# A change to a kernel

A Trainium2 kernel in Tile for eight cores. Each change is traced through the code before it is run; then its result is given, and at the end why.

## The inputs

From the reference program:

~~~python
kernel_name = 'mk_adj_resnorm_d4_adj_r2_0f46ea'
~~~

The reference program's inputs, by name, type and shape, before any split over the cores:

~~~text
x: bfloat16 [32, 256, 128]
adj: bfloat16 [256, 256]
L0_gnn_bias_in: bfloat16 [256, 128]
L0_gnn_bias_out: bfloat16 [256, 128]
L0_gnn_gate_w_in: bfloat16 [128, 1]
L0_gnn_gate_b_in: bfloat16 [256, 1]
L0_gnn_gate_w_out: bfloat16 [128, 1]
L0_gnn_gate_b_out: bfloat16 [256, 1]
L0_gnn_loop_gate: bfloat16 [128, 1]
L1_gnn_W1: bfloat16 [256, 128]
L1_gnn_b1: bfloat16 [256]
L1_gnn_g1: bfloat16 [256]
L1_gnn_be1: bfloat16 [256]
L1_gnn_W2: bfloat16 [128, 256]
L1_gnn_b2: bfloat16 [128]
L1_gnn_g2: bfloat16 [128]
L1_gnn_be2: bfloat16 [128]
L2_gnn_W: bfloat16 [128, 128]
L2_gnn_a: bfloat16 [256, 1]
L3_gnn_Wg0: bfloat16 [128, 128]
L3_gnn_bg0: bfloat16 [128]
L3_gnn_Wg1: bfloat16 [128, 128]
L3_gnn_bg1: bfloat16 [128]
L3_gnn_Wih: bfloat16 [4, 512, 128]
L3_gnn_Whh: bfloat16 [4, 512, 128]
L3_gnn_bih: bfloat16 [4, 512]
L3_gnn_bhh: bfloat16 [4, 512]
~~~

## The kernel

This version passes the check below.

~~~python
import numpy as np
import ml_dtypes
import concourse.bass as bass
import concourse.tile as tile
from concourse import mybir
from concourse.libnrt import ArmIdentity
from concourse.replica_groups import get_dma_mask_from_physical
F32 = mybir.dt.float32
BF = mybir.dt.bfloat16
ACTF = mybir.ActivationFunctionType
ALU = mybir.AluOpType
AX = mybir.AxisListType
P = 128
B, N, D = 4, 256, 128
EPS = 1e-5
NEG = -1.0e30
GROUPS = [list(range(8))]
def input_shard_spec():
    return {"x": (("core_a", "core_b", "hbm"), None, None)}
def _sel_consts():
    out = np.zeros((40, 6), np.float32)
    for r in range(8):
        for k, col in enumerate((0, 2, 1, 3, 3)):
            out[r * 5 + k, col] = 1.0 / 8
        for k, w in enumerate((0.5, 0.5, 0.5 / 512, 0.5)):
            out[r * 4 + k, 4 + k % 2] = w / 8
    return out
def kernel(tc, ins, outs):
    nc = tc.nc
    out = outs[0][:, :, :]
    ins = {k: v[tuple(slice(None) for _ in v.shape)] for k, v in ins.items()}
    V, S, T, G = nc.vector, nc.scalar, nc.tensor, nc.gpsimd
    mm = T.matmul
    id_dram = nc.inline_tensor(np.eye(P, dtype=np.float32).astype(ml_dtypes.bfloat16), name="eye")
    sel_dram = nc.inline_tensor(_sel_consts(), name="sel")
    with tc.sbuf_pool(name="const", bufs=1) as cp, tc.sbuf_pool(name="work", bufs=2) as wp:
        def ct(shape, dt, name):
            return cp.tile(shape, dt, name=name)
        x_sb = ct([P, B, 2, D], BF, "x_sb")
        ident_t = ct([P, P], BF, "ident")
        ident = ident_t[:]
        adj_sb = ct([P, 2, N], BF, "adj_sb")
        gw = ct([P, 3], BF, "gw")
        gb = ct([P, 3, 2], BF, "gb")
        bio = ct([P, 2, 2, D], BF, "bio")
        ones = ct([P, 512], BF, "ones")
        for h, q in enumerate((nc.sync, nc.scalar)):
            q.dma_start(out=x_sb[:, 2 * h : 2 * h + 2].rearrange("p b c d -> p b (c d)"), in_=ins["x"][2 * h : 2 * h + 2].rearrange("b (p c) d -> p b (c d)", c=2))
        nc.gpsimd.dma_start(out=ident, in_=id_dram[:, :])
        nc.sync.dma_start(out=adj_sb[:].rearrange("p c m -> p (c m)"), in_=ins["adj"].rearrange("(p c) m -> p (c m)", c=2))
        S.preload_act_table_set("natural_log_exp_and_others")
        V.memset(gb[:], 0.0)
        V.memset(ones[:], 1.0)
        lb = ct([P, 16, D], BF, "lb")
        V.memset(lb[:], 0.0)
        mean_t = ct([P, P], BF, "meanm")
        meanm = mean_t[:]
        V.memset(meanm, 1.0 / P)
        epst = ct([P, 3], F32, "epst")
        V.memset(epst[:, 0:1], EPS)
        V.memset(epst[:, 1:2], 1.0)
        V.memset(epst[:, 2:3], (EPS / D) ** 0.5)
        eps_c, one_c = epst[:, 0:1], epst[:, 1:2]
        mhalf = ct([P, 8], F32, "mhalf")
        V.memset(mhalf[:], -0.5)
        for k, io in enumerate(("in", "out")):
            nc.gpsimd.dma_start(out=gb[:, k, :], in_=ins["L0_gnn_gate_b_" + io].rearrange("(p c) o -> p (c o)", c=2))
        for k, nm in enumerate(("L0_gnn_gate_w_in", "L0_gnn_gate_w_out", "L0_gnn_loop_gate")):
            (nc.sync if k == 1 else nc.scalar).dma_start(out=gw[:, k : k + 1], in_=ins[nm])
        for k, io in ((1, "out"), (0, "in")):
            nc.sync.dma_start(out=bio[:, k].rearrange("p c d -> p (c d)"), in_=ins["L0_gnn_bias_" + io].rearrange("(p c) d -> p (c d)", c=2))
        w1 = ct([P, 2, D], BF, "w1")
        nc.sync.dma_start(out=w1[:], in_=ins["L1_gnn_W1"].rearrange("(k h) d -> h k d", k=2))
        w2 = ct([P, 2, P], BF, "w2")
        nc.sync.dma_start(out=w2[:].rearrange("o k h -> o (k h)"), in_=ins["L1_gnn_W2"])
        sel = ct([40, 6], F32, "sel")
        nc.gpsimd.dma_start(out=sel[:], in_=sel_dram[:, :])
        prm = ct([8, P], BF, "prm")
        nc.gpsimd.dma_start(out=prm[0:2, :], in_=ins["L2_gnn_a"].rearrange("(k d) o -> k (d o)", k=2))
        nc.gpsimd.dma_start(out=prm[2:4, :], in_=ins["L1_gnn_g1"].rearrange("(k d) -> k d", k=2))
        nc.sync.dma_start(out=prm[4:6, :], in_=ins["L1_gnn_be1"].rearrange("(k d) -> k d", k=2))
        nc.sync.dma_start(out=prm[6:7, :], in_=ins["L1_gnn_g2"].rearrange("(k d) -> k d", k=1))
        nc.sync.dma_start(out=prm[7:8, :], in_=ins["L1_gnn_be2"].rearrange("(k d) -> k d", k=1))
        wl2 = ct([P, D], BF, "wl2")
        nc.sync.dma_start(out=wl2[:], in_=ins["L2_gnn_W"])
        wih = ct([P, 16, D], BF, "wih")
        whh = ct([P, 16, D], BF, "whh")
        for w, nm in ((wih, "L3_gnn_Wih"), (whh, "L3_gnn_Whh")):
            nc.sync.dma_start(out=w[:], in_=ins[nm].rearrange("l (g h) d -> h (l g) d", g=4))
        wg = ct([P, 2, D], BF, "wg")
        bg = ct([P, 2, D], BF, "bg")
        for k in range(2):
            nc.sync.dma_start(out=wg[:, k], in_=ins[f"L3_gnn_Wg{k}"])
            nc.sync.dma_start(out=bg[:, k], in_=ins[f"L3_gnn_bg{k}"].rearrange("(k d) -> k d", k=1).to_broadcast([P, D]))
        for k, nm in enumerate(("L3_gnn_bih", "L3_gnn_bhh")):
            nc.sync.dma_start(out=lb[k : k + 1].rearrange("k l d -> k (l d)"), in_=ins[nm].rearrange("(k l) d -> k (l d)", k=1))
        cenm_t = ct([P, P], BF, "cenm")
        cenm = cenm_t[:]
        V.tensor_scalar(cenm, ident, -1.0 / P, None, ALU.add)
        identf_t = ct([P, P], F32, "identf")
        identf = identf_t[:]
        V.tensor_copy(identf, ident)
        cenmf_t = ct([P, P], F32, "cenmf")
        cenmf = cenmf_t[:]
        V.tensor_scalar(cenmf, ident, -1.0 / P, None, ALU.add)
        sel4, sel2 = sel[0:40, 0:4], sel[0:32, 4:6]
        every1 = ct([40, P], F32, "every1")
        every2 = ct([32, P], F32, "every2")
        def rsqrt(dst, src, shift):
            S.activation(dst, src, ACTF.Ln, bias=shift)
            S.activation(dst, dst, ACTF.Exp, scale=-0.5)
        fl = lambda t: t.rearrange("d b c p -> d (b c p)")
        GR = range(2)
        ET = mybir.EngineType
        order = tc.manual_schedule(engines={ET.PE, ET.Activation, ET.DVE, ET.Pool})
        order.__enter__()
        BANK = 2048
        taken = []
        with tc.psum_pool(name="pp1", bufs=7) as pp:
            def pst(dt=F32, cols=512):
                taken.append(len(taken) % 7)
                return pp.tile([P, cols], dt, tag="ps", name="ps", bufs=7, offset=0)
            def warm(n, cols=512):
                pt = pp.tile([P, 512], F32, tag="warm", name="warm", bufs=1, offset=7 * BANK)
                for i in range(n):
                    mm(pt[:, 0:cols], lhsT=ones[:, 0:P], rhs=ones[:, 0:cols], start=True, stop=True)
            def allreduce(rows, k, every, sel, fill):
                ps = pst()
                for i, (stat, rhs) in enumerate(rows):
                    mm(ps[:k, 0:P], lhsT=stat, rhs=rhs, start=(i == 0), stop=(i == len(rows) - 1))
                row = wp.tile([k, P], F32, name=f"strow{k}")
                V.tensor_copy(row[:], ps[:k, 0:P])
                with tc.collective(replica_groups=GROUPS, shared_outs=[every[:]], sems=1) as cc:
                    (recv,) = cc.sems
                    inc = cc.remote_dma_broadcast_einops(every[:], row[:], remote_sem=recv, repeat="R k c -> S (R k) c")
                    fill()
                    cc.wait_inc(recv, inc, acquire=[every[:]])
                ps2 = pst()
                mm(ps2[:, 0 : sel.shape[1]], lhsT=every[:], rhs=sel, start=True, stop=True)
                return ps2
            warm(5)
            dneg = wp.tile([P, 2, P], BF, name="dneg")
            for c in range(2):
                V.scalar_tensor_tensor(dneg[:, c, :], adj_sb[:, c, c::2], -1.0, ident, ALU.mult, ALU.mult)
            xT = ct([P, B, 2, P], BF, "xT")
            for h in range(2):
                px = pst(BF, 512)
                px4 = px[:].rearrange("d (b c p) -> d b c p", b=2, c=2)
                for b in range(2):
                    for c in range(2):
                        T.transpose(px4[:, b, c, :], x_sb[:, 2 * h + b, c, :], ident)
                (V.tensor_copy if h else S.copy)(xT[:, 2 * h : 2 * h + 2].rearrange("d b c p -> d (b c p)"), px[:])
            pa = pst(BF, 512)
            pa4 = pa[:].rearrange("q (cm cn p) -> q cm cn p", cm=2, cn=2)
            for cm in range(2):
                for cn in range(2):
                    T.transpose(pa4[:, cm, cn, :], adj_sb[:, cn, cm::2], ident)
            pg = pst()
            pg4 = pg[:, 0:24].rearrange("p (k b c) -> p k b c", k=3, b=B)
            for b in range(B):
                mm(pg4[:, :, b, :], lhsT=ident, rhs=gb[:], start=(b == 0), stop=False)
            for b in range(B):
                for c in range(2):
                    mm(pg4[:, :, b, c], lhsT=xT[:, b, c, :], rhs=gw[:], start=False, stop=(b == B - 1 and c == 1))
            gt = wp.tile([P, 3, B, 2], F32, name="gt")
            gtf = gt[:].rearrange("p k b c -> p (k b c)")
            S.activation(gtf, pg[:, 0:24], ACTF.Exp, scale=-1.0)
            adjT = ct([P, 2, 2, P], BF, "adjT")
            V.tensor_copy(adjT[:].rearrange("q a b p -> q (a b p)"), pa[:])
            adj4 = adjT[:].rearrange("q a b p -> q (a b) p")
            adjf = [adjT[:, cm].rearrange("q c p -> q (c p)") for cm in range(2)]
            eye2 = ident.unsqueeze(1).to_broadcast([P, 2, P])
            pd = pst()
            for cm in range(2):
                mm(pd[:, 0:N].rearrange("q (c p) -> q p c", c=2), lhsT=ones[:, 0:P], rhs=adj_sb[:, cm, :].rearrange("q (p c) -> q p c", c=2), start=(cm == 0), stop=False)
            for cm in range(2):
                mm(pd[:, 0:N], lhsT=ones[:, 0:P], rhs=adjf[cm], start=False, stop=False)
            mm(pd[:, 0:N], lhsT=ones[:, 0:P], rhs=dneg[:].rearrange("q c p -> q (c p)"), start=False, stop=False)
            for c in range(2):
                for cm in range(2):
                    mm(pd[:, N + c : N + c + 1], lhsT=adj_sb[:, cm, c::2], rhs=ones[:, 0:1], start=False, stop=False)
                for cm in range(2):
                    mm(pd[:, N + c : N + c + 1], lhsT=adjT[:, cm, c, :], rhs=ones[:, 0:1], start=False, stop=False)
                mm(pd[:, N + c : N + c + 1], lhsT=dneg[:, c, :], rhs=ones[:, 0:1], start=False, stop=(c == 1))
            pys = []
            for c in range(2):
                py = pst()
                for cm in range(2):
                    mm(py[:].rearrange("p (b d) -> p b d", b=B), lhsT=adjT[:, cm, c, :], rhs=x_sb[:, :, cm, :], start=(cm == 0), stop=(cm == 1))
                pys.append(py)
            gs = wp.tile([P, 4, B, 2], F32, name="gs")
            V.tensor_scalar(gtf, gtf, 1.0, None, ALU.add)
            V.reciprocal(gs[:, 0:3].rearrange("p k b c -> p (k b c)"), gtf)
            V.tensor_tensor(out=gs[:, 3], in0=gs[:, 0], in1=gs[:, 1], op=ALU.add)
            an = wp.tile([P, 2, 2, P], BF, name="an")
            for cm in range(2):
                G.tensor_copy(an[:, cm, 1 - cm, :], adjT[:, cm, 1 - cm, :])
            dinv = ct([P, 2 * P + 2], F32, "dinv")
            dinv3 = dinv[:, 0:N].rearrange("q (c p) -> q c p", c=2)
            def gate(k, c):
                return gs[:, k, :, c : c + 1].to_broadcast([P, B, D])
            tt = [[wp.tile([P, B, D], BF, name=f"t{k}") for k in range(4)] for c in range(2)]
            pms = [pst() for c in range(2)]
            pw = pst(BF, 512)
            w12T = ct([P, 4, P], BF, "w12T")
            for c in range(2):
                t1, t2, t3, t4 = tt[c]
                G.tensor_tensor(out=t4[:], in0=bio[:, 1, c : c + 1, :].to_broadcast([P, B, D]), in1=gate(1, c), op=ALU.mult)
                for b in range(B):
                    S.activation(t2[:, b, :], x_sb[:, b, c, :], ACTF.Copy, scale=gs[:, 2, b, c : c + 1])
                if c == 1:
                    rsqrt(dinv[:], pd[:, 0 : N + 2], one_c)
                (G if c else V).tensor_tensor(out=t3[:], in0=bio[:, 0, c : c + 1, :].to_broadcast([P, B, D]), in1=gate(0, c), op=ALU.mult)
                V.tensor_tensor(out=t1[:], in0=pys[c][:].rearrange("p (b d) -> p b d", b=B), in1=gate(3, c), op=ALU.mult)
                for i, t in enumerate((t4, t1, t2, t3) if c else (t3, t4, t2, t1)):
                    mm(pms[c][:], lhsT=ident, rhs=t[:].rearrange("p b d -> p (b d)"), start=(i == 0), stop=(i == 3))
                if c == 0:
                    for k in range(2):
                        T.transpose(pw[:, k * P : (k + 1) * P], w1[:, k, :], ident)
                        T.transpose(pw[:, (2 + k) * P : (3 + k) * P], w2[:, k, :], ident)
            warm(4)
            pprm = pst(BF, 512)
            T.transpose(pprm[:, 0:8], prm[:], ident[0:8, 0:8])
            T.transpose(pprm[:, P : 2 * P], wl2[:], ident)
            prmF = ct([P, 8], F32, "prmF")
            wa = ct([P, 2], BF, "wa")
            prmT = wp.tile([P, 2], BF, name="prmT")
            wl2T = wp.tile([P, P], BF, name="wl2T")
            S.copy(w12T[:].rearrange("q k p -> q (k p)"), pw[:])
            G.tensor_tensor(out=an[:].rearrange("q a b p -> q (a b) p")[:, 0::3, :], in0=adj4[:, 0::3, :], in1=eye2, op=ALU.add)
            ahat = ct([P, 2, 2, P], BF, "ahat")
            anD = wp.tile([P, 2, 2, P], F32, name="anD")
            ars = ct([P, 2], F32, "ars")
            arsb = ct([P, 2], BF, "arsb")
            for cm in range(2):
                G.tensor_tensor(out=anD[:, cm], in0=an[:, cm], in1=dinv3, op=ALU.mult)
            def scale_rows(cm):
                S.activation(ahat[:, cm].rearrange("q c p -> q (c p)"), anD[:, cm].rearrange("q c p -> q (c p)"), ACTF.Copy, scale=dinv[:, N + cm : N + cm + 1], accum_out=ars[:, cm : cm + 1])
            asum = ct([P, 2, P], BF, "asum")
            maskr = ct([P, 2, 2, P], BF, "maskr")
            G.tensor_tensor(out=asum[:], in0=adjT[:, 0], in1=adjT[:, 1], op=ALU.add)
            x1 = ct([P, B, 2, D], BF, "x1")
            vs = [wp.tile([P, B, D], BF, name="v") for c in range(2)]
            mvs = [wp.tile([P, B, 2], F32, name="mv") for c in range(2)]
            rss = [wp.tile([P, B], F32, name="rs") for c in range(2)]
            nms = [wp.tile([P, B], F32, name="nm") for c in range(2)]
            def apply1(c, bs, eng):
                for b in bs:
                    if eng is S:
                        S.activation(x1[:, b, c, :], vs[c][:, b, :], ACTF.Identity, bias=nms[c][:, b : b + 1], scale=rss[c][:, b : b + 1])
                    else:
                        V.tensor_scalar(x1[:, b, c, :], vs[c][:, b, :], mvs[c][:, b, 0:1], rss[c][:, b : b + 1], ALU.subtract, ALU.mult)
            for c in range(2):
                v = vs[c]
                V.scalar_tensor_tensor(v[:], pms[c][:].rearrange("p (b d) -> p b d", b=B), 0.0, x_sb[:, :, c, :], ALU.max, ALU.add)
                if c == 1:
                    V.scalar_tensor_tensor(nms[0][:], mvs[0][:, :, 0], -1.0, rss[0][:], ALU.mult, ALU.mult)
                    scale_rows(0)
                    apply1(0, (0, 1), S)
                st = wp.tile([P, B, 6], F32, name="st")
                for b in range(B):
                    V.bn_stats(st[:, b, :], v[:, b, :])
                for b in range(B):
                    V.bn_aggr(mvs[c][:, b, :], st[:, b, :])
                rsqrt(rss[c][:], mvs[c][:, :, 1], eps_c)
            apply1(0, (2, 3), V)
            scale_rows(1)
            G.tensor_scalar(arsb[:], ars[:], 1.0 / (B * N), None, ALU.mult)
            V.tensor_copy(prmF[:], pprm[:, 0:8])
            V.tensor_copy(prmT[:], pprm[:, 0:2])
            V.tensor_copy(wl2T[:], pprm[:, P : 2 * P])
            apply1(1, (0,), V)
            V.scalar_tensor_tensor(nms[1][:], mvs[1][:, :, 0], -1.0, rss[1][:], ALU.mult, ALU.mult)
            apply1(1, (3,), S)
            apply1(1, (1, 2), V)
            aggT = ct([P, B, N], BF, "aggT")
            z = [[None, None], [None, None]]
            st1 = wp.tile([P, 2, 6], F32, name="st1")
            paggs = [pst() for b in range(B)]
            psm = pst()
            for cm in range(2):
                for b in range(B):
                    if cm == 0 and b == 3:
                        warm(2)
                    mm(paggs[b][:, 0:N], lhsT=x1[:, b, cm, :], rhs=ahat[:, cm].rearrange("q c p -> q (c p)"), start=(cm == 0), stop=(cm == 1))
            for b in range(B):
                (V.tensor_copy if b % 2 else S.copy)(aggT[:, b], paggs[b][:, 0:N])
            stat1 = wp.tile([P, 5], F32, name="stat1")
            magg = wp.tile([P, 5], BF, name="magg")
            G.memset(stat1[:], 0.0)
            G.memset(magg[:], 0.0)
            junk = wp.tile([P, 512], BF, name="junk")
            for h in range(2):
                for k in range(2):
                    z[k][h] = pst()
                for i in range(2):
                    for k in range(2):
                        mm(z[k][h][:, i * N : (i + 1) * N], lhsT=w12T[:, k, :], rhs=aggT[:, 2 * h + i], start=(i == 0), stop=(i == 1))
                V.bn_stats(st1[:, h, :], z[0][h][:])
                S.activation(junk[:], z[1][h][:], ACTF.Square, scale=(B * N) ** -0.5, accum_out=stat1[:, 3 + h : 4 + h])
                if h == 0:
                    for cm in range(2):
                        for b in range(B):
                            mm(psm[:, 0:1], lhsT=x1[:, b, cm, :], rhs=arsb[:, cm : cm + 1], start=(cm == 0 and b == 0), stop=(cm == 1 and b == B - 1))
                    V.tensor_copy(magg[:, 2:3], psm[:, 0:1])
            V.bn_aggr(stat1[:, 0:2], st1[:].rearrange("p h s -> p (h s)"))
            V.scalar_tensor_tensor(stat1[:, 1:2], stat1[:, 0:1], stat1[:, 0:1], stat1[:, 1:2], ALU.mult, ALU.add)
            wihT = ct([P, 16, P], BF, "wihT")
            whhT = ct([P, 16, P], BF, "whhT")
            def spare():
                return pp.tile([P, 512], BF, tag="warm", name="spare", bufs=1, offset=7 * BANK)
            def lstm_weights(src, dst, q, eng, tile=None):
                pt = tile or pst(BF, 512)
                for i in range(4):
                    T.transpose(pt[:, i * P : (i + 1) * P], src[:, 4 * q + i, :], ident)
                eng(dst[:, 4 * q : 4 * q + 4].rearrange("d g h -> d (g h)"), pt)
            x1T = ct([P, B, N], BF, "x1T")
            def x1_T(h, eng):
                px = pst(BF, 512)
                px4 = px[:].rearrange("d (b c p) -> d b c p", b=2, c=2)
                for b in range(2):
                    for c in range(2):
                        T.transpose(px4[:, b, c, :], x1[:, 2 * h + b, c, :], ident)
                eng(x1T[:, 2 * h : 2 * h + 2].rearrange("d b n -> d (b n)"), px[:])
            for h in range(2):
                x1_T(h, S.copy)
            lstm_weights(wih, wihT, 0, S.copy, spare())
            def fill1():
                pwa = pst()
                mm(pwa[:, 0:2], lhsT=wl2T[:], rhs=prmT[:], start=True, stop=True)
                V.tensor_copy(wa[:], pwa[:, 0:2])
                for c in range(2):
                    V.tensor_scalar(maskr[:, c].rearrange("p c q -> p q c"), adj_sb[:, c, :].rearrange("p (q c) -> p q c", c=2), 0.0, NEG, ALU.is_equal, ALU.mult)
                warm(2)
            psc = [[None, None] for g in GR]
            pcs = []
            def fill2():
                for g in GR:
                    pc = pst()
                    mm(pc[:].rearrange("d (b n) -> d b n", b=2), lhsT=cenm, rhs=x1T[:, g::2, :], start=True, stop=False)
                    pcs.append(pc)
                lstm_weights(wih, wihT, 3, S.copy, spare())
                lstm_weights(whh, whhT, 1, lambda d, s_: S.copy(d, s_[:]))
            def masks(g):
                for ci in range(2):
                    psc[g][ci] = pst()
                    mm(psc[g][ci][:].rearrange("p (b j) -> p b j", b=2), lhsT=ident, rhs=maskr[:, ci : ci + 1].rearrange("p a c q -> p a (c q)").to_broadcast([P, 2, N]), start=True, stop=False)
            def bn_rs(ps, k, gamma):
                m2 = wp.tile([P, k], F32, name=f"m2_{k}")
                for i in range(k):
                    V.tensor_scalar(m2[:, i : i + 1], ps[:, i : i + 1], ps[:, i : i + 1], ps[:, k + i : k + i + 1], ALU.mult, ALU.subtract)
                rs = wp.tile([P, k], F32, name=f"rs_{k}")
                S.activation(rs[:], m2[:], ACTF.Ln, bias=eps_c, scale=-1.0)
                S.activation(rs[:], rs[:], ACTF.Exp, scale=-0.5)
                mg = wp.tile([P, k], F32, name=f"mg_{k}")
                V.tensor_tensor(out=mg[:], in0=ps[:, 0:k], in1=gamma, op=ALU.mult)
                return rs, mg
            rs1, mg1 = bn_rs(allreduce([(magg[:], w12T[:, 1, :]), (stat1[:], identf)], 5, every1, sel4, fill1), 2, prmF[:, 2:4])
            nmg1 = wp.tile([P, 1], F32, name="nmg1")
            V.tensor_scalar(nmg1[:], mg1[:, 0:1], -1.0, None, ALU.mult)
            t1c = wp.tile([P, 1], F32, name="t1c")
            S.activation(t1c[:], nmg1[:], ACTF.Identity, bias=prmF[:, 4:5], scale=rs1[:, 0:1])
            s1c = wp.tile([P, 2], F32, name="s1c")
            V.tensor_tensor(out=s1c[:], in0=rs1[:], in1=prmF[:, 2:4], op=ALU.mult)
            u1 = wp.tile([P, 2], F32, name="u1")
            V.tensor_scalar(u1[:, 1:2], mg1[:, 1:2], rs1[:, 1:2], prmF[:, 5:6], ALU.mult, ALU.subtract)
            hid = ct([P, 2, B * N], BF, "hid")
            o2 = ct([P, B * N], BF, "o2")
            st2 = wp.tile([P, 2, 6], F32, name="st2")
            stat2 = wp.tile([P, 4], F32, name="stat2")
            warm(4)
            wpt = {}
            for q in (1, 2):
                lstm_weights(wih, wihT, q, lambda d, s_: wpt.update({q: s_}), spare() if q == 1 else None)
            parts = ((0, 512), (512, 768), (768, 1024))
            for lo, hi in parts:
                S.activation(hid[:, 0, lo:hi], z[0][lo // 512][:, lo % 512 : lo % 512 + hi - lo], ACTF.Relu, bias=t1c[:], scale=s1c[:, 0:1])
            for lo, hi in parts:
                V.tensor_scalar(hid[:, 1, lo:hi], z[1][lo // 512][:, lo % 512 : lo % 512 + hi - lo], s1c[:, 1:2], u1[:, 1:2], ALU.mult, ALU.max)
            pos = []
            for i, (lo, hi) in enumerate(parts):
                po = pst()
                for k in range(2):
                    mm(po[:, 0 : hi - lo], lhsT=w12T[:, 2 + k, :], rhs=hid[:, k, lo:hi], start=(k == 0), stop=(k == 1))
                if i:
                    V.bn_stats(st2[:, i - 1, :], po[:, 0 : hi - lo])
                pos.append(po)
            S.activation(o2[:, 0:512], pos[0][:], ACTF.Copy, accum_out=stat2[:, 2:3])
            S.activation(junk[:], pos[0][:], ACTF.Square, scale=512 ** -0.5, accum_out=stat2[:, 3:4])
            S.copy(wihT[:, 4:8].rearrange("d g h -> d (g h)"), wpt[1][:])
            for (lo, hi), po in list(zip(parts, pos))[1:]:
                S.copy(o2[:, lo:hi], po[:, 0 : hi - lo])
            S.copy(wihT[:, 8:12].rearrange("d g h -> d (g h)"), wpt[2][:])
            V.bn_aggr(stat2[:, 0:2], st2[:].rearrange("p h s -> p (h s)"))
            V.scalar_tensor_tensor(stat2[:, 1:2], stat2[:, 0:1], stat2[:, 0:1], stat2[:, 1:2], ALU.mult, ALU.add)
            ps2 = allreduce([(stat2[:], identf)], 4, every2, sel2, fill2)
            late = []
            for src, dst, q in ((whh, whhT, 2), (whh, whhT, 3)):
                lstm_weights(src, dst, q, lambda d, s_: late.append((d, s_[:])))
            rs2, mg2 = bn_rs(ps2, 1, prmF[:, 6:7])
            nmg2 = wp.tile([P, 1], F32, name="nmg2")
            V.tensor_scalar(nmg2[:], mg2[:], -1.0, None, ALU.mult)
            cs2 = ct([P, P], BF, "cs2")
            V.tensor_scalar(cs2[:], cenm, rs2[:, 0:1], prmF[:, 6:7], ALU.mult, ALU.mult)
            u2 = wp.tile([P, 1], F32, name="u2")
            V.tensor_scalar(u2[:], nmg2[:], rs2[:, 0:1], prmF[:, 7:8], ALU.mult, ALU.add)
            x2T = [ct([P, 2, 2, P], BF, f"x2T{g}") for g in GR]
            x3T = [ct([P, 2, 2, P], BF, f"x3T{g}") for g in GR]
            hT = [ct([P, 2, N], BF, f"hT{g}") for g in GR]
            sq = [wp.tile([P, 512], BF, name="sq") for g in GR]
            pvs = []
            S.copy(*late[0])
            o2b = o2[:].rearrange("d (b n) -> d b n", b=B)
            pcb = [pc[:].rearrange("d (b n) -> d b n", b=2) for pc in pcs]
            mm(pcb[0], lhsT=cs2[:], rhs=o2b[:, 0::2, :], start=False, stop=True)
            mm(ps2[:, 4:5], lhsT=cenmf, rhs=u2[:], start=True, stop=True)
            mm(pcb[1], lhsT=cs2[:], rhs=o2b[:, 1::2, :], start=False, stop=True)
            shift2 = wp.tile([P, 1], F32, name="shift2")
            V.tensor_copy(shift2[:], ps2[:, 4:5])
            def shifted(g, c, eng):
                d, s_ = fl(x2T[g][:])[:, c * N : (c + 1) * N], pcs[c][:, g * N : (g + 1) * N]
                if eng is S:
                    S.activation(d, s_, ACTF.Identity, bias=shift2[:])
                else:
                    V.tensor_scalar(d, s_, shift2[:], None, ALU.add)
            shifted(0, 0, S)
            shifted(0, 1, V)
            shifted(1, 0, S)
            masks(0)
            pwhs, pxs = [None, None], [None, None]
            S.copy(*late[1])
            def rows(g):
                pwhs[g] = pst()
                pxs[g] = pst(BF, 512) if g else spare()
                for k in range(4):
                    mm(pwhs[g][:, k * P : (k + 1) * P], lhsT=x2T[g][:, k // 2, k % 2, :], rhs=wl2[:], start=True, stop=True)
                for k in range(4):
                    T.transpose(pxs[g][:, k * P : (k + 1) * P], x2T[g][:, k // 2, k % 2, :], ident)
            rs2n = [wp.tile([P, 4], F32, name="rs2n") for g in GR]
            s2n = [wp.tile([P, 4], BF, name="s2n") for g in GR]
            s18 = [wp.tile([P, 4], F32, name="s18") for g in GR]
            def score_terms(g):
                pv2 = pvs[g][:, 4:12].rearrange("p (k t) -> p k t", t=2)
                V.tensor_tensor(out=s2n[g][:], in0=pv2[:, :, 1], in1=rs2n[g][:], op=ALU.mult)
                V.scalar_tensor_tensor(s18[g][:], pv2[:, :, 0], 0.8, rs2n[g][:], ALU.mult, ALU.mult)
            biases = [[wp.tile([P, 4], F32, name=f"smb{k}") for k in range(2)] for g in GR]
            whs = [wp.tile([P, 4, D + 1], BF, name="wh") for g in GR]
            x2r = [wp.tile([P, 4, D], BF, name="x2r") for g in GR]
            mxs = [wp.tile([P, 2, 2], F32, name="mx") for g in GR]
            def scores(g, cis=range(2)):
                for ci in cis:
                    pc = psc[g][ci]
                    for k in range(4):
                        mm(pc[:, k * P : (k + 1) * P], lhsT=s2n[g][:, k : k + 1].to_broadcast([P, P]), rhs=ident, start=False, stop=(k == 3))
            def row_max(g, ci):
                V.tensor_reduce(mxs[g][:, :, ci], psc[g][ci][:].rearrange("p (b j) -> p b j", b=2), AX.X, ALU.max)
            def maxima(g, cis):
                c = slice(cis[0], 4, 3 - len(cis))
                mx = mxs[g][:].rearrange("p b c -> p (b c)")[:, c]
                s1 = s18[g][:, c]
                mn = wp.tile([P, 2 * len(cis)], F32, name="mn")
                mp = wp.tile([P, 2 * len(cis)], F32, name="mp")
                V.scalar_tensor_tensor(mn[:], mx, -0.2, s1, ALU.mult, ALU.add)
                V.scalar_tensor_tensor(mp[:], mx, -1.0, s1, ALU.mult, ALU.subtract)
                V.scalar_tensor_tensor(biases[g][0][:, c], mx, -1.0, mn[:], ALU.mult, ALU.min)
                V.scalar_tensor_tensor(biases[g][1][:, c], mx, -0.2, mp[:], ALU.mult, ALU.min)
            def scaled(g, dst, src, eng, ks=range(4)):
                if eng is S:
                    for k in ks:
                        S.activation(dst[:, k, :], src[:, k, :], ACTF.Copy, scale=rs2n[g][:, k : k + 1])
                else:
                    c = slice(ks[0], ks[-1] + 1)
                    V.tensor_tensor(out=dst[:, c], in0=src[:, c], in1=rs2n[g][:, c].unsqueeze(2).to_broadcast([P, len(ks), D]), op=ALU.mult)
            def scale_wh(g, eng, ks):
                if ks[0] == 0:
                    G.memset(whs[g][:, :, D : D + 1], 1.0)
                scaled(g, whs[g][:, :, 0:D], pwhs[g][:].rearrange("p (k o) -> p k o", k=4), eng, ks)
            def scale_x2(g, eng, ks=range(4)):
                scaled(g, x2r[g][:], pxs[g][:].rearrange("p (k o) -> p k o", k=4), eng, ks)
            exs = {}
            def soft(g, b, cis=range(2), ks=range(2)):
                if (g, b) not in exs:
                    exs[g, b] = [wp.tile([P, 2, N], BF, name=f"ex{k}", bufs=4) for k in range(3)]
                ex = exs[g, b]
                for ci in cis:
                    for k in ks:
                        S.activation(ex[k][:, ci, :], psc[g][ci][:, b * N : (b + 1) * N], ACTF.Exp, bias=biases[g][k][:, 2 * b + ci : 2 * b + ci + 1], scale=(1.0, 0.2)[k])
            def larger(g, b, eng=V):
                ex = exs[g, b]
                eng.tensor_tensor(out=ex[2][:], in0=ex[0][:], in1=ex[1][:], op=ALU.max)
            def flip(g, b):
                pt = pst(BF, 512)
                pt4 = pt[:].rearrange("j (a c i) -> j a c i", a=2, c=2)
                for ci in range(2):
                    for cj in range(2):
                        T.transpose(pt4[:, cj, ci, :], exs[g, b][2][:, ci, cj * P : (cj + 1) * P], ident)
                exs[g, b] = pt
            vv = [wp.tile([P, 4, D], F32, name="v3") for g in GR]
            mv3 = [wp.tile([P, 4, 2], F32, name="mv3") for g in GR]
            def attend(g, b, copy=V.tensor_copy):
                pT = wp.tile([P, 2, 2, P], BF, name="pT")
                copy(pT[:].rearrange("j a c i -> j (a c i)"), exs[g, b][:])
                pv = pst()
                pv3 = pv[:, 0 : 2 * (D + 1)].rearrange("p (c o) -> p c o", c=2)
                for ci in range(2):
                    for cj in range(2):
                        mm(pv3[:, ci, :], lhsT=pT[:, cj, ci, :], rhs=whs[g][:, 2 * b + cj, :], start=(cj == 0), stop=(cj == 1))
                exs[g, b] = pv3
            def residual(g, b):
                pv3 = exs[g, b]
                rsm = wp.tile([P, 2], F32, name="rsm")
                st = wp.tile([P, 2, 6], F32, name="st3")
                V.reciprocal(rsm[:], pv3[:, :, D])
                for ci in range(2):
                    k = 2 * b + ci
                    V.scalar_tensor_tensor(vv[g][:, k, :], pv3[:, ci, 0:D], rsm[:, ci : ci + 1], x2r[g][:, k, :], ALU.mult, ALU.add)
                for ci in range(2):
                    V.bn_stats(st[:, ci, :], vv[g][:, 2 * b + ci, :])
                for ci in range(2):
                    V.bn_aggr(mv3[g][:, 2 * b + ci, :], st[:, ci, :])
            x3 = [ct([P, 2, 2, D], BF, f"x3r{g}") for g in GR]
            rs3 = [wp.tile([P, 4], F32, name="rs3") for g in GR]
            nm3 = [wp.tile([P, 4], F32, name="nm3") for g in GR]
            def norm3_scale(g, b, bias=True):
                k = slice(2 * b, 2 * b + 2)
                G.tensor_scalar(rs3[g][:, k], mv3[g][:, k, 1], EPS, None, ALU.add)
                if bias:
                    G.tensor_scalar(nm3[g][:, k], mv3[g][:, k, 0], -1.0, None, ALU.mult)
                G.tensor_tensor(out=rs3[g][:, k], in0=rs3[g][:, k], in1=mhalf[:, 0:2], op=ALU.pow)
                if bias:
                    G.tensor_tensor(out=nm3[g][:, k], in0=nm3[g][:, k], in1=rs3[g][:, k], op=ALU.mult)
            def norm3(g, engines):
                mv, rs, nm = mv3[g], rs3[g], nm3[g]
                for k, eng in engines:
                    if eng is S:
                        S.activation(x3[g][:, k // 2, k % 2, :], vv[g][:, k, :], ACTF.Identity, bias=nm[:, k : k + 1], scale=rs[:, k : k + 1])
                    else:
                        eng.tensor_scalar(x3[g][:, k // 2, k % 2, :], vv[g][:, k, :], mv[:, k, 0:1], rs[:, k : k + 1], ALU.subtract, ALU.mult)
            agg = {}
            def halves(apart):
                t = [pst() for i in range(1 + apart)]
                return [t[b][:, 0:N] if apart else t[0][:, b * N : (b + 1) * N] for b in range(2)]
            def agg_part(g, src, name, b, copy, apart=False):
                if b == 0:
                    agg[g, name] = wp.tile([P, 2, 2, P], BF, name=name)
                    agg[g, name, "ps"] = halves(apart)
                pa = agg[g, name, "ps"][b]
                for cm in range(2):
                    mm(pa, lhsT=src[:, b, cm, :], rhs=adjf[cm], start=(cm == 0), stop=(cm == 1))
                if copy:
                    copy(agg[g, name][:, b].rearrange("d c p -> d (c p)"), pa)
            def aggregate(g, src, name, copies, apart=False):
                for b in range(2):
                    agg_part(g, src, name, b, None, apart)
                for b in range(2):
                    copies[b](agg[g, name][:, b].rearrange("d c p -> d (c p)"), agg[g, name, "ps"][b])
            s_relu = lambda d, s_: S.activation(d, s_, ACTF.Relu)
            v_relu = lambda d, s_: V.tensor_scalar(d, s_, 0.0, None, ALU.max)
            def bias0(g, apart=False):
                ph = halves(apart)
                for b in range(2):
                    for c in range(2):
                        mm(ph[b][:, c * D : (c + 1) * D], lhsT=asum[:, c, :], rhs=bg[:, 0, :], start=(c == 0 and (apart or b == 0)), stop=False)
                agg[g, "c0"] = ph, apart
            def conv0(g, relus):
                ph, apart = agg[g, "c0"]
                h1 = wp.tile([P, 2, 2, D], BF, name="h1")
                for b in range(2):
                    for c in range(2):
                        mm(ph[b][:, c * D : (c + 1) * D], lhsT=agg[g, "a1"][:, b, c, :], rhs=wg[:, 0, :], start=False, stop=(c == 1 and (apart or b == 1)))
                for b in range(2):
                    relus[b](h1[:, b].rearrange("p c o -> p (c o)"), ph[b])
                agg[g, "h1"] = h1
            def bias1(g, apart=False):
                ph = halves(apart)
                for b in range(2):
                    mm(ph[b], lhsT=bg[:, 1, :], rhs=asum[:].rearrange("q c p -> q (c p)"), start=(apart or b == 0), stop=False)
                agg[g, "c1"] = ph, apart
            def conv1(g, bs=range(2)):
                ph, apart = agg[g, "c1"]
                for b in bs:
                    mm(ph[b], lhsT=wg[:, 1, :], rhs=agg[g, "a2"][:, b].rearrange("d c p -> d (c p)"), start=False, stop=(apart or b == 1))
            def relu1(g, b, relu):
                src = agg[g, "c1"][0][b]
                relu(hT[g][:, b].rearrange("d (p c) -> d c p", c=2), src.rearrange("d (c p) -> d c p", c=2))
            def x3_T(g, px):
                for k in range(4):
                    T.transpose(px[:, k * P : (k + 1) * P], x3[g][:, k % 2, k // 2, :], ident)
                V.tensor_copy(fl(x3T[g][:]), px[:])
            I_, F_, G_, O_ = range(4)
            class Step:
                def __init__(self, tiles, g, p, t, b=0, nb=2, q=None):
                    self.tiles, self.g, self.p, self.t, self.nb = tiles, g, p, t, nb
                    nw = N // p
                    lo, hi = (0, nw) if q is None else (q * nw // 2, (q + 1) * nw // 2)
                    self.n = nb * (hi - lo)
                    self.xv = hT[g][:, b : b + nb, t + lo * p : t + p * (hi - 1) + 1 : p]
                def bias_part(self):
                    one_bank, views = self.tiles()
                    self.ga, self.gb = views
                    if self.t == 0:
                        self.slots = [(G_, self.ga[:, 0]), (O_, self.gb[:, 0]), (I_, self.gb[:, 1])]
                        self.firsts, self.ends = ((0,), (2,)) if one_bank else ((0, 1), (0, 2))
                    else:
                        self.slots = [(G_, self.ga[:, 0]), (O_, self.ga[:, 1]), (I_, self.gb[:, 0]), (F_, self.gb[:, 1])]
                        self.firsts, self.ends = (0, 2), (1, 3)
                    for i, (s, t) in enumerate(self.slots):
                        mm(t[:, 0 : self.n], lhsT=lb[:, 4 * (self.p - 1) + s, :], rhs=ones[:, 0 : self.n], start=(i in self.firsts), stop=False)
                def x_part(self):
                    for i, (s, t) in enumerate(self.slots):
                        mm(t[:, 0 : self.n].rearrange("h (b w) -> h b w", b=self.nb), lhsT=wihT[:, 4 * (self.p - 1) + s, :], rhs=self.xv, start=False, stop=(self.t == 0 and i in self.ends))
                def h_part(self, prev):
                    for i, (s, t) in enumerate(self.slots):
                        mm(t[:, 0 : self.n], lhsT=whhT[:, 4 * (self.p - 1) + s, :], rhs=prev.hn[:, 0 : self.n], start=False, stop=(i in self.ends))
                def gates(self, prev=None):
                    n = self.n
                    self.sg = wp.tile([P, 3, 256], BF, name="sg", bufs=4)
                    self.cg = prev.cn if prev else wp.tile([P, 2, 256], BF, name="cg", bufs=6)
                    S.activation(self.cg[:, 0, 0:n], self.ga[:, 0, 0:n], ACTF.Tanh)
                    k = 0 if self.t == 0 else 1
                    S.activation(self.sg[:, k : k + 2, 0:n], self.gb[:, :, 0:n], ACTF.Sigmoid)
                def out_gate(self):
                    if self.t > 0:
                        S.activation(self.sg[:, 0, 0 : self.n], self.ga[:, 1, 0 : self.n], ACTF.Sigmoid)
                def products(self):
                    n = self.n
                    self.cn = wp.tile([P, 2, 256], BF, name="cg", bufs=6)
                    if self.t == 0:
                        V.tensor_tensor(out=self.cn[:, 1, 0:n], in0=self.sg[:, 1, 0:n], in1=self.cg[:, 0, 0:n], op=ALU.mult)
                    else:
                        self.pr = wp.tile([P, 2, 256], BF, name="prd", bufs=4)
                        V.tensor_tensor(out=self.pr[:, :, 0:n], in0=self.sg[:, 1:3, 0:n], in1=self.cg[:, :, 0:n], op=ALU.mult)
                def cell(self):
                    n = self.n
                    if self.t > 0:
                        V.tensor_tensor(out=self.cn[:, 1, 0:n], in0=self.pr[:, 0, 0:n], in1=self.pr[:, 1, 0:n], op=ALU.add)
                def tanh_c(self):
                    self.tch = wp.tile([P, 256], BF, name="tch", bufs=4)
                    S.activation(self.tch[:, 0 : self.n], self.cn[:, 1, 0 : self.n], ACTF.Tanh)
                def hidden(self):
                    n, nb = self.n, self.nb
                    if self.t == self.p - 1:
                        V.tensor_tensor(out=self.xv, in0=self.sg[:, 0, 0:n].rearrange("h (b w) -> h b w", b=nb), in1=self.tch[:, 0:n].rearrange("h (b w) -> h b w", b=nb), op=ALU.mult)
                    else:
                        self.hn = wp.tile([P, 256], BF, name="hn", bufs=4)
                        V.tensor_tensor(out=self.hn[:, 0:n], in0=self.sg[:, 0, 0:n], in1=self.tch[:, 0:n], op=ALU.mult)
            VC, SC = V.tensor_copy, S.copy
            for g in GR:
                f = fl(x2T[g][:])
                for lo, hi in ((0, N), (N, 2 * N)) if g == 0 else ((0, 2 * N),):
                    V.tensor_tensor(out=sq[g][:, lo:hi], in0=f[:, lo:hi], in1=f[:, lo:hi], op=ALU.mult)
                if g == 0:
                    shifted(1, 1, V)
                pv = pst()
                for k in range(4):
                    mm(pv[:, 4 + 2 * k : 6 + 2 * k], lhsT=f[:, k * P : (k + 1) * P], rhs=wa[:], start=(k == 0), stop=False)
                for k in range(4):
                    mm(pv[:, k : k + 1], lhsT=sq[g][:, k * P : (k + 1) * P], rhs=meanm[:, 0:1], start=False, stop=(k == 3))
                rsqrt(rs2n[g][:], pv[:, 0:4], eps_c)
                pvs.append(pv)
                if g == 0:
                    rows(0)
                    scale_wh(0, S, (0, 1))
            score_terms(0)
            scores(0)
            rows(1)
            masks(1)
            scale_x2(0, V)
            scale_wh(0, S, (2, 3))
            scale_wh(1, S, (0, 1))
            row_max(0, 0)
            maxima(0, (0,))
            score_terms(1)
            row_max(0, 1)
            maxima(0, (1,))
            scores(1)
            soft(0, 0, (0,))
            soft(0, 1, (0,), (0,))
            soft(0, 0, (1,))
            soft(0, 1, (0,), (1,))
            soft(0, 1, (1,))
            row_max(1, 0)
            scale_wh(1, V, (2, 3))
            larger(0, 0)
            row_max(1, 1)
            warm(4)
            flip(0, 0)
            warm(2)
            attend(0, 0, SC)
            maxima(1, (0, 1))
            larger(0, 1)
            scale_x2(1, V, (0, 1))
            soft(1, 0, (0,))
            flip(0, 1)
            warm(2)
            soft(1, 0, (1,), (0,))
            attend(0, 1, SC)
            residual(0, 0)
            norm3_scale(0, 0)
            soft(1, 0, (1,), (1,))
            soft(1, 1)
            S.preload_act_table_set("sigmoid_and_others")
            larger(1, 0)
            flip(1, 0)
            residual(0, 1)
            norm3_scale(0, 1)
            warm(4)
            larger(1, 1)
            flip(1, 1)
            attend(1, 0)
            scale_x2(1, V, (2, 3))
            attend(1, 1)
            residual(1, 0)
            norm3(0, [(0, S), (1, S), (2, S), (3, G)])
            norm3_scale(1, 0, False)
            aggregate(0, x3[0], "a1", (SC, SC))
            bias0(0)
            residual(1, 1)
            norm3_scale(1, 1, False)
            norm3(1, [(0, V), (1, V)])
            bias0(1, True)
            bias1(0)
            conv0(0, (s_relu, s_relu))
            x3_T(0, pp.tile([P, 512], BF, tag="xt", name="xt", bufs=1, offset=7 * BANK))
            norm3(1, [(2, V), (3, V)])
            aggregate(0, agg[0, "h1"], "a2", (SC, SC))
            agg_part(1, x3[1], "a1", 0, SC, True)
            conv1(0)
            relu1(0, 0, s_relu)
            relu1(0, 1, s_relu)
            def one_bank():
                v = pst()[:].rearrange("p (a s n) -> p a s n", a=2, s=2)
                return True, (v[:, 0], v[:, 1])
            def a_bank_each():
                return False, [pst()[:].rearrange("p (s n) -> p s n", s=2) for k in range(2)]
            def a_bank_each_7():
                t = [pp.tile([P, 512], F32, tag="f7", name="f7", bufs=1, offset=7 * BANK), pst()]
                return False, [v[:].rearrange("p (s n) -> p s n", s=2) for v in t]
            first = [Step(one_bank, 0, 1, 0, 0, 1, q) for q in range(2)] + [Step(a_bank_each if g else a_bank_each_7, g, 1, 0, b, 1) for g, b in ((0, 1), (1, 0), (1, 1))]
            def first_gates(k):
                first[k].gates()
                first[k].products()
            def first_end(k):
                first[k].tanh_c()
                first[k].hidden()
            agg_part(1, x3[1], "a1", 1, VC, True)
            for k in range(2):
                first[k].bias_part()
            first[0].x_part()
            conv0(1, (v_relu, v_relu))
            first[1].x_part()
            first_gates(0)
            first[2].bias_part()
            first[1].gates()
            agg_part(1, agg[1, "h1"], "a2", 0, VC, True)
            first[1].products()
            first_end(0)
            first[2].x_part()
            first[2].gates()
            agg_part(1, agg[1, "h1"], "a2", 1, VC, True)
            bias1(1, True)
            conv1(1, (0,))
            first[3].bias_part()
            relu1(1, 0, s_relu)
            first[2].products()
            conv1(1, (1,))
            relu1(1, 1, v_relu)
            first[3].x_part()
            first_end(1)
            first_end(2)
            first[4].bias_part()
            first[4].x_part()
            first_gates(3)
            first_gates(4)
            first_end(3)
        out5 = out.rearrange("(r g b) (q k) d -> (b q) r g (k d)", g=2, b=2, k=4)
        with tc.psum_pool(name="pp2", bufs=1, reuse_waits="tile") as pp:
            banks = [7, *taken[-7:]]
            turn = []
            def bank(tag, k, shape):
                return pp.tile(shape, F32, tag=f"{tag}{k}", name=tag, bufs=1, offset=banks[k] * BANK)
            def two_banks():
                turn.append(len(turn) % 3)
                return False, [bank("gp", 2 * turn[-1] + k, [P, 2, 256]) for k in range(2)]
            steps = [[Step(two_banks, g, p, t) for p in range(2, 5) for t in range(p)] for g in GR]
            A, BB = steps
            K = len(A)
            def ahead(st):
                if st:
                    st.bias_part()
                    if st.t > 0:
                        st.x_part()
            def rest(st, prev):
                if st:
                    if st.t > 0:
                        st.h_part(prev)
                    else:
                        st.x_part()
            nxt = lambda seq, k: seq[k] if k < K else None
            A[0].bias_part()
            A[0].x_part()
            BB[0].bias_part()
            A[1].bias_part()
            A[1].x_part()
            xt1 = pp.tile([P, 512], BF, tag="xt", name="xt", bufs=1, offset=banks[7] * BANK)
            pfs = [bank("pf", 6 + g, [P, 512]) for g in GR]
            def final_products(g, src, nodes):
                for r in nodes:
                    lhsT = src[g][:, r % 2, :, r // 2 :: 2] if src is x3T else src[g][:, :, r::4]
                    mm(pfs[g][:, r * P : (r + 1) * P], lhsT=lhsT, rhs=cenm, start=(src is x3T and r in (0, 3)), stop=(src is hT and r in (2, 3)))
            sums = [wp.tile([P, 4], F32, name="va") for g in GR]
            gath = [ct([P, 8, 4 * D], BF, f"gath{g}") for g in GR]
            fins = [t[:, 0, :] for t in gath]
            def square(g, r):
                sq = wp.tile([P, D], F32, name="sqf")
                S.activation(sq[:], pfs[g][:, r * P : (r + 1) * P], ACTF.Square, bias=epst[:, 2:3], scale=D**-0.5, accum_out=sums[g][:, r : r + 1])
            stf = [wp.tile([P, 3, 6], F32, name="stf") for g in GR]
            def stats(g, r):
                V.bn_stats(stf[g][:, r, :], pfs[g][:, r * P : (r + 1) * P])
            def variances(g, lo, hi):
                mvf = wp.tile([P, 3, 2], F32, name="mvf")
                for r in range(lo, hi):
                    V.bn_aggr(mvf[:, r, :], stf[g][:, r, :])
                V.tensor_scalar(sums[g][:, lo:hi], mvf[:, lo:hi, 1], EPS, None, ALU.add)
            def keep_warm(n):
                for i in range(n):
                    mm(pfs[1][:], lhsT=ones[:, 0:P], rhs=ones[:], start=True, stop=True)
            def power(g, lo, hi):
                va = sums[g][:, lo:hi]
                G.tensor_tensor(out=va, in0=va, in1=mhalf[:, lo:hi], op=ALU.pow)
            def scale(g, lo, hi):
                src, dst = (t[:, lo * P : hi * P].rearrange("p (k d) -> p k d", d=P) for t in (pfs[g], fins[g]))
                V.tensor_tensor(out=dst, in0=src, in1=sums[g][:, lo:hi].unsqueeze(2).to_broadcast([P, hi - lo, P]), op=ALU.mult)
            ARM_OF = {arm.logical: arm for arm in (ArmIdentity(k, n=128) for k in range(128))}
            def deliver(g, h):
                cols = slice(3 * D, 4 * D) if h else slice(0, 3 * D)
                pair = slice(2 * h * D, 2 * (h + 1) * D)
                recv = cc.sems[2 * g + h]
                for arm in tc.SwitchCoreId([ET.Pool, ET.SP], n=128):
                    rank = arm.logical % 8
                    root = ARM_OF[arm.logical - rank]
                    mask = lambda a: get_dma_mask_from_physical(a.pa.phys, root.pa.phys)
                    if rank:
                        cc.remote_dma(gath[g][:, rank, cols], gath[g][:, 0, cols], remote_sem=recv, pid=root.pa.pnc, routing_id=root.pa.rid, dma_engine_mask=mask(arm))
                    else:
                        if (g, h) == (0, 0):
                            cc.wait_entry_barrier(synchronizes=[])
                        inc = sum(bin(mask(ARM_OF[arm.logical + r])).count("1") for r in range(1, 8))
                        cc.wait_inc(recv, inc, acquire=[gath[g][:, 1:8, cols]])
                        nc.sync.dma_start(out=out5[:, :, g, pair], in_=gath[g][:, :, pair])
            gather = tc.collective(replica_groups=GROUPS, shared_outs=[t[:] for t in gath], sems=4)
            cc = gather.__enter__()
            beside = {
                (0, "b"): [lambda: stats(0, 0)],
                (1, "c"): [lambda: stats(0, 1), lambda: variances(0, 0, 2)],
                (1, "t"): [lambda: square(0, 2), lambda: power(0, 0, 3)],
                (1, "a"): [lambda: stats(1, 0)],
                (1, "b"): [lambda: scale(0, 0, 3), lambda: deliver(0, 0)],
                (2, "c"): [lambda: variances(1, 0, 1)],
                (2, "t"): [lambda: square(1, 1), lambda: square(1, 2), lambda: power(1, 0, 3)],
                (2, "b"): [lambda: scale(1, 0, 3), lambda: deliver(1, 0)],
            }
            for k in range(K):
                a, b = A[k], BB[k]
                pa_ = A[k - 1] if a.t else None
                pb_ = BB[k - 1] if b.t else None
                bprev = BB[k - 1] if k else first[-1]
                an_, bn_ = nxt(A, k + 1), nxt(BB, k + 1)
                def more(place):
                    for f in beside.get((a.t, place), ()) if a.p == 4 else ():
                        f()
                a.gates(pa_)
                a.products()
                bprev.tanh_c()
                bprev.hidden()
                if k:
                    ahead(an_)
                if a.t == 0 and k:
                    bn_.bias_part()
                rest(b, pb_)
                a.cell()
                a.out_gate()
                more("c")
                if a.t and bn_:
                    bn_.bias_part()
                more("t")
                a.tanh_c()
                a.hidden()
                rest(an_, a)
                if not k:
                    x3_T(1, xt1)
                    bn_.bias_part()
                if bn_ and bn_.t:
                    bn_.x_part()
                if a.p == 2:
                    keep_warm(2)
                if a.p == 3 and a.t < 2:
                    final_products(a.t, x3T, range(3))
                if a.p == 4 and a.t == 0:
                    final_products(0, hT, range(3))
                    final_products(1, hT, range(3))
                more("a")
                b.gates(pb_)
                b.products()
                b.cell()
                more("b")
                b.out_gate()
                more("o")
            final_products(0, x3T, [3])
            final_products(0, hT, [3])
            square(0, 3)
            BB[K - 1].tanh_c()
            power(0, 3, 4)
            BB[K - 1].hidden()
            final_products(1, x3T, [3])
            final_products(1, hT, [3])
            scale(0, 3, 4)
            square(1, 3)
            deliver(0, 1)
            power(1, 3, 4)
            scale(1, 3, 4)
            deliver(1, 1)
            gather.__exit__(None, None, None)
        order.__exit__(None, None, None)
~~~

## The check

Each version is built for the chip and then run in the instruction-level simulator with its race detector on. The run must end, and the outputs must be finite and agree with the reference within bounds. A version can fail by a data race, a semaphore race, a deadlock, NaN or inf, wrong values, a read of memory that it has not written, or a refusal by the build. The simulator fills memory that was never written with NaN and refuses most reads of bytes that still belong to an earlier tile. Tile gives a tile its slot at its first write; tiles of one tag take their slots in the order in which the code first writes them, while other ready work may be reordered; a deadlock over slots is found when the kernel is built.

## Change 1, to the kernel above

~~~diff
--- before.py
+++ after.py
@@ -586,6 +586,7 @@
             def x3_T(g, px):
                 for k in range(4):
                     T.transpose(px[:, k * P : (k + 1) * P], x3[g][:, k % 2, k // 2, :], ident)
+            def x3_T_copy(g, px):
                 V.tensor_copy(fl(x3T[g][:]), px[:])
             I_, F_, G_, O_ = range(4)
             class Step:
@@ -721,7 +722,9 @@
             bias0(1, True)
             bias1(0)
             conv0(0, (s_relu, s_relu))
-            x3_T(0, pp.tile([P, 512], BF, tag="xt", name="xt", bufs=1, offset=7 * BANK))
+            xt0 = pp.tile([P, 512], BF, tag="xt", name="xt", bufs=1, offset=7 * BANK)
+            x3_T(0, xt0)
+            x3_T_copy(0, xt0)
             norm3(1, [(2, V), (3, V)])
             aggregate(0, agg[0, "h1"], "a2", (SC, SC))
             agg_part(1, x3[1], "a1", 0, SC, True)
@@ -803,6 +806,7 @@
             A[1].bias_part()
             A[1].x_part()
             xt1 = pp.tile([P, 512], BF, tag="xt", name="xt", bufs=1, offset=banks[7] * BANK)
+            x3_T(1, xt1)
             pfs = [bank("pf", 6 + g, [P, 512]) for g in GR]
             def final_products(g, src, nodes):
                 for r in nodes:
@@ -888,7 +892,7 @@
                 a.hidden()
                 rest(an_, a)
                 if not k:
-                    x3_T(1, xt1)
+                    x3_T_copy(1, xt1)
                     bn_.bias_part()
                 if bn_ and bn_.t:
                     bn_.x_part()
~~~

### Trace

1. Hunks in order.
 - `x3_T` is cut into two helpers: `x3_T` keeps four PE transposes into `px`, and `x3_T_copy(g, px)` holds the one VectorE copy into `x3T[g]`.
 - The g=0 call becomes `xt0` (tag "xt", offset `7 * BANK`), then transposes, then copy.
 - `x3_T(1, xt1)` is added after `A[1].x_part()`, writing PSUM at `banks[7] * BANK`.
 - In the loop at k=0, `x3_T(1, xt1)` becomes `x3_T_copy(1, xt1)`.
 No semaphore, shape or tag is new.

2. g=0. The sequence is four transposes into `xt0`, then `V.tensor_copy(fl(x3T[0][:]), px[:])`, with nothing between. PE and DVE receive the same instructions in the same places as before. The tile is still BF [128,512], 1 KiB of a bank. Names: `x3_T_copy` uses `x3T`, `V` and `fl`, all defined above it. This hunk alters nothing in the instruction stream.

3. Which bank does g=1 use? `banks = [7, *taken[-7:]]`, so `banks[7]` is `taken[-1]`, the number that the kernel counts, mod 7, for the last `pst()`. The last calls come from `first[4].bias_part()` through `a_bank_each`: two `pst()`, so ga is `taken[-2]` and gb is `taken[-1]`. The moved transposes therefore land on the bank that this count gives to `first[4].gb`.

4. Can PE overwrite gb while ScalarE still reads it? The reader is `S.activation(self.sg[:, k : k + 2, 0:n], self.gb[:, :, 0:n], ACTF.Sigmoid)`, from `first_gates(4)`. Formerly the transposes followed `rest(an_, a)`, whose h_part needs `A[0].hidden()`, so that sigmoid was long finished. Now that indirect order is gone. The direct order comes from the slot: `xt1` takes memory held by a tile of `pp1`, and the pool is opened with `reuse_waits="tile"`, so its first write waits for that tile's accessors. `A[1].bias_part()` just before relies on the same wait: its gp4 and gp5 sit on `banks[4]` and `banks[5]`, that is `taken[-4]` and `taken[-3]`, the banks counted for `first[3]`. The PSUM page makes a same-bank PE write and ACT read an error, so this wait is essential; it is present.

5. Could the wait close a cycle? By that count PE stands at `x3_T(1, xt1)` until the `first[4]` sigmoid. That sigmoid needs `first[4].x_part()`, issued earlier on PE, and earlier ACT work: `first_gates(3)`, the ends of steps 1 and 2. Its buffers: "sg" has 4, and before the fifth step 0's is released by `first_end(0)`; "cg" has 6, and before the ninth step 1's cg is read last in `first[1].products()`. None of these needs PE work behind the transposes. No cycle.

6. Is `x3[1]` complete? Its four rows are written by `norm3(1, [(0, V), (1, V)])` and `norm3(1, [(2, V), (3, V)])`, both well before, and `agg_part(1, x3[1], "a1", ...)` already reads them. They are never rewritten. The source closes.

7. Does anything touch `banks[7]` between transposes and copy? PE order at k=0: `rest(b, pb_)` writes gp2/gp3 (`banks[2]`, `banks[3]`); `rest(an_, a)` writes gp4/gp5; `ahead` is skipped since k is 0. Then the copy, then `bn_.bias_part()` on turn 0 (gp0/gp1, bank 7 and `banks[1]`). The first write of `pfs[1]` ("pf7", `banks[7]`) is `keep_warm(2)` after the copy in code, and it waits for `xt1` to be released. The tile() call of `pfs` after the transposes is harmless because a slot is given at first write.

8. Do has_written bits suffer? Per the Trainium skill's PSUM page a 2-byte transpose clears its bank's bits. By the count in step 3 that bank held `first[4]`'s group, which is finished, with `stop` at i=2, and `keep_warm` begins with `start=True`. The open groups of A[0], BB[0] and A[1] lie in `banks[0]` to `banks[5]`, seven distinct residues plus 7, so their bits stand.

9. The copy itself keeps its place on DVE: after `a.hidden()` of A[0]. It waits only on the transposes, now earlier, so PE at `keep_warm` waits on DVE and DVE on nothing later. `x3T[1]` is first read by `final_products(a.t, x3T, range(3))` at p=3, t=1, far behind. Middle trips and the last (k=8) have no changed line.

10. Operands: bf16 `x3` against bf16 `ident` into bf16 PSUM, even counts at aligned starts, legal as before. The riskiest new access is the early transpose into the bank counted for `first[4].gb`; the per-tile reuse wait of `pp2` closes it. Forecast: the version should pass.

Verdict before the run: it passes the check (chance of passing: 93 in 100).

### Result

The version passed the check.

## Why change 1 passed

A near version deadlocked:

~~~text
concourse.bass_interp.DeadlockException: Deadlock detected!
Tile xt_1052 (needed by I-1133, InstMatmult from kernel.py::588) is waiting for a slot of tag 'xt' (without tag= or offset=, a tile's tag is its name) of pool 'pp2' (bufs=1); live tiles on the bytes of that tag's free slots: pf_1054.
If tiles on the same bytes must be live at the same time, give one of them other bytes, for example with offset= or a larger ring window.
Core 0, ins I-1134, InstMatmult from kernel.py::588 deadlocked waiting for instruction I-1133, InstMatmult from kernel.py::588 to start in instruction I-1134
[cut]
~~~

From that version to this one:

~~~diff
--- before.py
+++ after.py
@@ -587,4 +587,5 @@
                 for k in range(4):
                     T.transpose(px[:, k * P : (k + 1) * P], x3[g][:, k % 2, k // 2, :], ident)
+            def x3_T_copy(g, px):
                 V.tensor_copy(fl(x3T[g][:]), px[:])
             I_, F_, G_, O_ = range(4)
@@ -722,5 +723,7 @@
             bias1(0)
             conv0(0, (s_relu, s_relu))
-            x3_T(0, pp.tile([P, 512], BF, tag="xt", name="xt", bufs=1, offset=7 * BANK))
+            xt0 = pp.tile([P, 512], BF, tag="xt", name="xt", bufs=1, offset=7 * BANK)
+            x3_T(0, xt0)
+            x3_T_copy(0, xt0)
             norm3(1, [(2, V), (3, V)])
             aggregate(0, agg[0, "h1"], "a2", (SC, SC))
@@ -804,4 +807,5 @@
             A[1].x_part()
             xt1 = pp.tile([P, 512], BF, tag="xt", name="xt", bufs=1, offset=banks[7] * BANK)
+            x3_T(1, xt1)
             pfs = [bank("pf", 6 + g, [P, 512]) for g in GR]
             def final_products(g, src, nodes):
@@ -888,7 +892,6 @@
                 a.hidden()
                 rest(an_, a)
-                if k == 1:
-                    x3_T(1, xt1)
                 if not k:
+                    x3_T_copy(1, xt1)
                     bn_.bias_part()
                 if bn_ and bn_.t:
~~~

The tight place is `banks[7]`, which `xt1` and `pfs[1]` (tag pf7) share. Order on it rests on code order under `manual_schedule`: the transposes, then `x3_T_copy(1, xt1)`, then the first write of pf7 in `keep_warm(2)`, all by trip k=0. So `xt1` is released by its copy before pf7 needs the bytes.

In the near version the transposes and their copy stood under `if k == 1`. The steps of k=0 and k=1 both have `a.p == 2`, so `keep_warm(2)` at k=0 had already given pf7 the bank. pf7 is used until `scale(1, 3, 4)` after the loop, and its later PE writes stand behind the transposes on PE. The message says this: `xt_1052` waits for a slot and the live tile is `pf_1054`.

The deciding rule, from the section "The check" and this message: a tile gets its slot at its first write and must wait while a live tile holds those bytes. The change writes before the loop and copies at k=0. The earlier holder, by the kernel's count gb of `first[4]`, needs no later PE work before its sigmoid, so waiting for it closes no cycle. The near version is refused at build, so it yields no program for a chip.

The trace in hindsight. Step 7 decided it: "The first write of `pfs[1]`" comes "after the copy in code". Its turns, gp2/gp3 for BB[0], gp4/gp5 for A[1] and gp0/gp1 for the next bias, recount correctly. Steps 3 and 5 also recount: by the kernel's mod-7 count gb is `taken[-1]`, and step 0's "sg" and step 1's "cg" are released before the fifth "sg" and the ninth "cg".

Step 8 has one false item, "The open groups of A[0]": A[0] has t=0 and its `x_part()` already gave `stop` at 0 and 2, so only BB[0] and A[1] are open; the conclusion stands, since those lie in `banks[2]` to `banks[5]`.

Step 4 rests on the unprinted meaning of `reuse_waits="tile"`; the race-detector pass shows no conflict in the simulator.

To carry over. When moving the first write of a tile that shares a bank with another tag, find the first and last use of that other tag under the fixed issue order, and check that the moved tile's last use comes before the first, or that the other tile's last use does not stand behind the moved write.
